# A change to a kernel

A Trainium2 kernel in raw Bass. Each change is traced through the code before it is run; then its result is given, and at the end why.

## The inputs

From the reference program:

~~~python
kernel_name = 'mk_adaln_d2_jaxref_r8_b175e1'
~~~

The reference program's inputs, by name, type and shape:

~~~text
L0_attn_x: float32 [16, 256, 128]
L0_attn_Wq: float32 [128, 128]
L0_attn_bq: float32 [128]
L0_attn_Wk: float32 [128, 128]
L0_attn_bk: float32 [128]
L0_attn_Wv: float32 [128, 128]
L0_attn_bv: float32 [128]
L0_attn_Wo: float32 [128, 128]
L0_attn_bo: float32 [128]
L0_attn_scale: float32 [1]
L0_ffn_router_weight: float32 [32, 128]
L0_ffn_e_score_bias: float32 [32]
L0_ffn_gate_up_proj: float32 [32, 128, 128]
L0_ffn_down_proj: float32 [32, 128, 64]
L0_ffn_shared_gate_w: float32 [128, 128]
L0_ffn_shared_up_w: float32 [128, 128]
L0_ffn_shared_down_w: float32 [128, 128]
L0_c: float32 [16, 128]
L0_wmod: float32 [128, 768]
L1_attn_qkv_w: float32 [384, 128]
L1_attn_qkv_b: float32 [384]
L1_attn_out_w: float32 [128, 128]
L1_attn_out_b: float32 [128]
L1_attn_gate_w: float32 [128, 128]
L1_attn_gate_b: float32 [128]
L1_attn_pos_bias: float32 [38, 16]
L1_attn_scale_embed: float32 [38, 8]
L1_attn_if_gain: float32 [16]
L1_ffn_Wr: float32 [128, 8]
L1_ffn_br: float32 [8]
L1_ffn_W1: float32 [8, 128, 128]
L1_ffn_b1: float32 [8, 128]
L1_ffn_W2: float32 [8, 128, 128]
L1_ffn_b2: float32 [8, 128]
L1_c: float32 [16, 128]
L1_wmod: float32 [128, 768]
~~~

## The kernel

This version passes the check below. Parts that the changes do not touch are left out, as marked.

~~~python
from contextlib import ExitStack
import numpy as np
import concourse.bass as bass
from concourse import mybir
ALU = mybir.AluOpType
ACT = mybir.ActivationFunctionType
AX_X = mybir.AxisListType.X
F32 = mybir.dt.float32
BF16 = mybir.dt.bfloat16
U32 = mybir.dt.uint32
P = 128
B, L, D = 16, 256, 128
T = B * L
NT = T // P
TB = L // P
H, HD = 16, 8
HJ, HG = 4, 4
E0, I0, TOP_K = 32, 64, 6
PAIRS = E0 // 2
E1 = 8
CAP = T // E1
# ... lines 22 to 38 left out
def shape_constants():
    freqs = (THETA ** (-np.arange(0, HD, 2, dtype=np.float32) / HD)).astype(np.float32)
    ang = np.arange(L, dtype=np.float32)[:, None] * freqs
    cos = np.repeat(np.cos(ang), 2, axis=1)
    sin = np.repeat(np.sin(ang), 2, axis=1)
    sin[:, 0::2] *= -1
    q, k = np.arange(P)[:, None], np.arange(P)[None, :]
    later = np.where(k > q, NEG, 0.0).astype(np.float32)
    masks = np.stack([np.tile(later[:, None], (1, 4, 1)), np.tile(later.T[:, None], (1, 4, 1))], 1)
    n = np.arange(L).reshape(TB, P).T[:, :, None]
    early = np.where(n < np.array(ORDER)[None, None, :], NEG, 0.0).astype(np.float32)
    pair = np.zeros((96, PAIRS, P), np.float32)
    for part in range(3):
        for e in range(E0):
            pair[32 * part + e, e // 2, 64 * (e % 2):64 * (e % 2) + 64] = 1
    return {
        "c_ident": np.eye(P, dtype=np.float32),
        "c_cos": np.repeat(cos.T, H, axis=0).astype(np.float32),
        "c_sin": np.repeat(sin.T, H, axis=0).astype(np.float32),
# ... lines 58 to 63 stand in the diff
    }
def build(nc, t, out):
    ctx = ExitStack()
    with ctx:
        def sb(name, shape, dt=F32):
            return ctx.enter_context(nc.sbuf_tensor(name, shape, dt))
        def sem(name):
            return ctx.enter_context(nc.semaphore(name))
        ps = ctx.enter_context(nc.psum_tensor("ps", [P, 8, 512], F32))
        s = {"out": out}
        s["ident"] = sb("ident", [P, P])
        s["identb"] = sb("identb", [P, P], BF16)
        s["x"] = sb("x", [P, NT, D])
# ... lines 77 to 84 left out
def load_stream(nc, s, t, ps, sb, sem):
    x, modT = s["x"], s["modT"]
    with ExitStack() as ctx:
# ... lines 88 to 92 left out
        loaded = ctx.enter_context(nc.semaphore("ls_loaded"))
# ... lines 94 to 98 left out
        def _(sp):
            sp.dma_start(cT[:], t["cT"]).then_inc(loaded, 16)
            sp.dma_start(wm[:], t["wmod"]).then_inc(loaded, 16)
            sp.dma_start(s["ident"][:], t["c_ident"]).then_inc(loaded, 16)
            sp.dma_start(x[:], t["L0_attn_x"].rearrange("b (k p) d -> p (b k) d", p=P)).then_inc(loaded, 16)
        @block.scalar
        def _(act):
            act.wait_ge(loaded, 64)
# ... lines 107 to 116 left out
        def _(v):
            c = Count()
            v.wait_ge(loaded, 64)
            nc.vector.tensor_copy(s["identb"][:], s["ident"][:]).then_inc(dve, c.up())
# ... lines 121 to 127 left out
            for layer in range(2):
                scales, gates = modT[:, layer, 1:6:3, :], modT[:, layer, 2:6:3, :]
                nc.vector.tensor_scalar(scales, scales, 1.0, None, ALU.add).then_inc(dve, c.up())
                nc.vector.tensor_scalar(g1[:, layer], gates, 0.0, 2.0, ALU.is_ge, ALU.mult).then_inc(dve, c.up())
                nc.vector.tensor_scalar(g2[:, layer], gates, -1.0, None, ALU.mult).then_inc(dve, c.up())
# ... lines 133 to 137 left out
                nc.vector.scalar_tensor_tensor(gates, g1[:, layer], -1.0, g2[:, layer], ALU.add, ALU.mult
# ... lines 139 to 157 left out
def attention0(nc, s, t, ps):
    x, modT, ident, identb = s["x"], s["modT"], s["ident"], s["identb"]
# ... lines 160 to 163 left out
    with ExitStack() as ctx:
        def sb(name, shape, dt=F32):
            return ctx.enter_context(nc.sbuf_tensor("a0_" + name, shape, dt))
        def sem(name):
            return ctx.enter_context(nc.semaphore("a0_" + name))
# ... lines 169 to 195 left out
        parts_d = nc.dram_tensor("a0_parts_d", [2 * 3, P, L], BF16).ap()
        nparts_d = nc.dram_tensor("a0_nparts_d", [H, 3, L], BF16).ap()
        loaded, cleared, masks_done = sem("loaded"), sem("cleared"), sem("masks_done")
# ... lines 199 to 207 left out
        d_full, d_read = sem("d_full"), sem("d_read")
# ... lines 209 to 224 left out
        def _(sp):
            sp.dma_start(w[:], t["a0_w"]).then_inc(loaded, 16)
            sp.dma_start(bcol[:], t["a0_b"]).then_inc(loaded, 16)
            sp.dma_start(bvrow[:], t["L0_attn_bv"].partition_broadcast(P)).then_inc(loaded, 16)
            sp.dma_start(scale[:], t["L0_attn_scale"].partition_broadcast(P)).then_inc(loaded, 16)
            sp.dma_start(cosk[:], t["c_cos"]).then_inc(loaded, 16)
            sp.dma_start(sink[:], t["c_sin"]).then_inc(loaded, 16)
            sp.dma_start(maskf[:], t["c_masks"]).then_inc(loaded, 16)
            sp.wait_ge(cleared, 2)
            def spread_parts(b):
# ... lines 235 to 238 left out
                for n, m in RUNS:
                    rows = slice(HD * n, HD * (n + m))
                    one = parts_d[TERMS[n][0]].rearrange("(d h) n -> d (h n)", h=H)
                    sp.dma_start(qs[rows, b.k % 3].rearrange("p h n -> p (h n)"),
                                 one.unsqueeze(0).to_broadcast([m, HD, H * L])).then_inc(spread, 16)
# ... lines 244 to 252 left out
        def _(pool):
            nc.gpsimd.memset(unit[:], 1.0).then_inc(cleared, 1)
            pool.wait_ge(cleared, 2)
            def rstd_of(b):
                pool.wait_ge(stats_done, b.x + 1)
                nc.gpsimd.tensor_tensor(rstd[:], mv[:, :, 1], s["eps"][:, 0:TB], ALU.add).then_inc(rstd_done, 1)
                pool.wait_ge(rstd_done, b.x * 2 + 1)
                nc.gpsimd.tensor_tensor(rstd[:], rstd[:], s["pm5"][:, 0:TB], ALU.pow).then_inc(rstd_done, 1)
            def split_parts(b):
                pool.wait_ge(rotated, b.x * 2 + 2)
                pool.wait_ge(a_read, b.x * A_STEPS + 3)
                nc.gpsimd.tensor_tensor(ra[:], ra[:], rb[:], ALU.add).then_inc(summed, 1)
                pool.wait_ge(summed, b.x * 4 + 1)
                hold(pool, stored, STORE, b, 0)
                nc.gpsimd.tensor_tensor(parts[:, :, 0, :], ra[:], unit[:].unsqueeze(2).to_broadcast([P, 2, L]), ALU.mult).then_inc(summed, 1)
# ... lines 268 to 270 left out
                nc.gpsimd.tensor_tensor(parts[:, :, 1, :], ra[:], unit[:].unsqueeze(2).to_broadcast([P, 2, L]), ALU.mult).then_inc(summed, 1)
# ... lines 272 to 278 left out
        def _(act):
# ... lines 280 to 282 left out
            def exps(g, n):
                def step(b):
# ... lines 285 to 288 left out
                    if n < 2:
                        dst, src = pr[:, g % 2, 2 * n:2 * n + 2, 0:L], ps[:, bank].rearrange("p (j n) -> p j n", j=2)
                    else:
                        dst, src = pr[:, g % 2, :, L:L + P], ps[:, bank].rearrange("p (j n) -> p j n", j=HJ)
                    nc.scalar.activation(dst, src, ACT.Exp).then_inc(exp_done, 1)
# ... lines 294 to 301 left out
            def turned(b):
                act.wait_ge(d_full, b.x * D_STEPS + 3)
                nc.scalar.activation(onT[:], ps[:, 7, 0:L], ACT.Copy).then_inc(d_read, 1)
            def projected(b):
                act.wait_ge(d_full, b.x * D_STEPS + 4)
# ... lines 307 to 314 left out
        def _(pe):
            pe.wait_ge(cleared, 2)
# ... lines 317 to 412 left out
            def turn_outputs(k):
                def step(b):
# ... lines 415 to 421 left out
                    mm.then_inc(d_full, 1)
                return step
            def turn_normal(b):
# ... lines 425 to 428 left out
                mm.then_inc(d_full, 1)
            def project_out(b):
                pe.wait_ge(d_read, b.x * D_STEPS + 3)
                nc.tensor.matmul(ps[:, 7, 0:L], w[:, 5, :], onT[:], start=True, stop=True).then_inc(d_full, 1)
            def turn_back(b):
# ... lines 434 to 436 left out
                mm.then_inc(d_full, 1)
# ... lines 438 to 448 left out
        def _(v):
            nc.vector.memset(ks[32:TOP + 3], 1.0).then_inc(cleared, 1)
            v.wait_ge(loaded, 112)
# ... lines 452 to 476 left out
            def rotate(which):
                def step(b):
# ... lines 479 to 482 left out
                    nc.vector.scalar_tensor_tensor(ra[:, which, :], ps[:, 6, 0:L], bcol[:, 2 * which:2 * which + 1],
                                                   cs[:], ALU.add, ALU.mult).then_inc(rotated, 1)
                    nc.vector.scalar_tensor_tensor(rb[:, which, :], ps[:, 6, L:2 * L],
                                                   bcol[:, 2 * which + 1:2 * which + 2], sn[:],
                                                   ALU.add, ALU.mult).then_inc(a_read, 1)
# ... lines 488 to 495 left out
            def maxima(g, n):
                def step(b):
                    v.wait_ge(m_full, b.x * UN + 3 * g + n + 1)
                    bank = ps[:, (3 * g + n) % 2]
                    if n < 2:
                        dst, src = nmax[:, b.k % 3, 1, 2 * n:2 * n + 2, g], bank.rearrange("p (j n) -> p j n", j=2)
                    else:
                        dst, src = nmax[:, b.k % 3, 0, :, g], bank.rearrange("p (j n) -> p j n", j=HJ)
                    nc.vector.tensor_reduce(dst, src, AX_X, ALU.max, negate=True).then_inc(m_read, 1)
# ... lines 505 to 519 left out
            def divide(k):
                def step(b):
                    oT = ps[:, 7].rearrange("p (g j r) -> p g j r", g=HG, j=HJ)
                    v.wait_ge(d_full, b.x * D_STEPS + 1 + k)
# ... lines 524 to 532 left out
            def residual(b):
                v.wait_ge(d_full, b.x * D_STEPS + 5)
                xs = x[:, bass.ds(b.x * TB, TB), :]
# ... lines 536 to 543 left out
def experts0(nc, s, t, ps):
    x, modT, ident = s["x"], s["modT"], s["ident"]
    NI, K, UNITS = T // MT, MT // P, PAIRS + 1
    HALVES = MT // L
    with ExitStack() as ctx:
        def sb(name, shape, dt=F32):
            return ctx.enter_context(nc.sbuf_tensor("e0_" + name, shape, dt))
        def sem(name):
            return ctx.enter_context(nc.semaphore("e0_" + name))
        wg, wu, wd = sb("wg", [P, UNITS, P]), sb("wu", [P, UNITS, P]), sb("wd", [P, UNITS, D])
        wr = sb("wr", [P, E0])
# ... lines 555 to 567 left out
        loaded, setup = sem("loaded"), sem("setup")
# ... lines 569 to 594 left out
        def _(sp):
            for dst, name in ((wg, "e0_wg"), (wu, "e0_wu"), (wd, "e0_wd"), (wr, "e0_wr"), (pairf, "c_pair")):
                sp.dma_start(dst[:], t[name]).then_inc(loaded, 16)
            sp.dma_start(bias[:], t["L0_ffn_e_score_bias"].partition_broadcast(P)).then_inc(loaded, 16)
        @block.gpsimd
        def _(pool):
            def rstd_of(b):
                pool.wait_ge(stats_done, b.x + 1)
                nc.gpsimd.tensor_tensor(rstd[:], mv[:, :, 1], s["eps"][:, 0:K], ALU.add).then_inc(rstd_done, 1)
# ... lines 604 to 634 left out
        def _(pe):
# ... lines 636 to 675 left out
            def turn_tokens(b):
# ... lines 677 to 679 left out
                for k in range(K):
                    mm = nc.tensor.transpose(ps[:, 1, k * P:(k + 1) * P], y[:, k, :], ident[:])
                mm.then_inc(a_full, 1)
            def route(b):
                pe.wait_ge(a_read, b.x * A + 1)
                for k in range(K):
                    mm = nc.tensor.matmul(ps[:, 1, k * E0:(k + 1) * E0], hT[:, b.k % 2, k * P:(k + 1) * P], wr[:],
                                          start=True, stop=True)
                mm.then_inc(a_full, 1)
            def turn_weights(b):
                pe.wait_ge(a_read, b.x * A + 2)
                pe.wait_ge(comb_done, b.x + 1)
                for k in range(K):
                    mm = nc.tensor.transpose(ps[0:E0, 1, k * P:(k + 1) * P], sel[:, k, :], ident[:])
# ... lines 694 to 697 left out
        def _(v):
            v.wait_ge(loaded, 96)
# ... lines 700 to 702 left out
            wide = [P, K, E0]
            lg = ps[:, 1, 0:K * E0].rearrange("p (k e) -> p k e", e=E0)
            def statistics(b):
                for k in range(K):
                    nc.vector.bn_stats(stat[:, k, :], x[:, bass.ds(b.x * K + k, 1), :].rearrange("p a d -> p (a d)")
                                       ).then_inc(dve, 1)
            def moments(b):
                v.wait_ge(dve, b.x * DVE + 4)
                hold(v, a_read, A, b, 0)
                nc.vector.tensor_copy(cb[:], modT[:, 0, 4, bass.ds(b.x * HALVES, HALVES)])
                nc.vector.tensor_copy(sbb[:], modT[:, 0, 3, bass.ds(b.x * HALVES, HALVES)])
# ... lines 714 to 716 left out
            def normalise(b):
                v.wait_ge(rstd_done, b.x * 2 + 2)
                for k in range(K):
                    n = nc.vector.tensor_scalar(y[:, k, :], x[:, bass.ds(b.x * K + k, 1), :].rearrange("p a d -> p (a d)"),
                                                mv[:, k, 0:1], rstd[:, k:k + 1], ALU.subtract, ALU.mult)
                n.then_inc(y_done, 1)
            def logits(b):
# ... lines 724 to 727 left out
                nc.vector.tensor_tensor(ex[:], lg, mx[:].unsqueeze(2).to_broadcast(wide), ALU.subtract
# ... lines 729 to 731 left out
            def softmax(b):
                c = Count(b.x * DVE + 5)
                v.wait_ge(exp_done, b.x + 1)
                nc.vector.tensor_reduce(den[:], ex[:], AX_X, ALU.add).then_inc(dve, c.up())
# ... lines 736 to 738 left out
                nc.vector.tensor_tensor(rw[:], ex[:], den[:].unsqueeze(2).to_broadcast(wide), ALU.mult
                                        ).then_inc(dve, c.up())
                v.wait_ge(dve, c.now())
                nc.vector.tensor_tensor(cor[:, :, 0:E0], rw[:], bias[:].unsqueeze(1).to_broadcast(wide), ALU.add
# ... lines 743 to 757 left out
            def chosen(b):
# ... lines 759 to 762 left out
                nc.vector.tensor_tensor(sel[:], sel[:], rw[:], ALU.mult).then_inc(dve, c.up())
                v.wait_ge(dve, c.now())
                nc.vector.tensor_reduce(den[:], sel[:], AX_X, ALU.add).then_inc(dve, c.up())
            def weights(b):
# ... lines 767 to 772 left out
                nc.vector.tensor_tensor(sel[:], sel[:], den[:].unsqueeze(2).to_broadcast(wide), ALU.mult
# ... lines 774 to 790 left out
            def hidden(u):
                def step(b):
# ... lines 793 to 796 left out
                    if u == 0:
                        nc.vector.tensor_tensor(hm[:, par], sg[:, par], ps[:, 4 + par], ALU.mult).then_inc(up_done, 1)
# ... lines 799 to 801 left out
                    nc.vector.tensor_tensor(up[:, par], sg[:, par], ps[:, 4 + par], ALU.mult).then_inc(up_done, 1)
                    v.wait_ge(up_done, b.x * UNITS + u + 1)
                    nc.vector.tensor_tensor(hm[:, par], up[:, par], ps[:, 6 + par], ALU.mult).then_inc(hidden_done, 1)
                return step
            def gate(b):
                hold(v, sum_read, 1, b, 0)
                nc.vector.tensor_copy(gb[:], modT[:, 0, 5, bass.ds(b.x * HALVES, HALVES)]).then_inc(gate_done, 1)
            def residual(b):
                v.wait_ge(o_full, b.x + 1)
                xs = x[:, bass.ds(b.x * K, K), :]
                nc.vector.tensor_tensor(xs, xs, ps[:, 1, :].rearrange("p (k d) -> p k d", d=D), ALU.add
                                        ).then_inc(o_read, 1)
            run(v, between([hidden(u) for u in range(UNITS)],
                           [(0, "A", statistics), (1, "A", moments), (2, "A", normalise), (3, "O", residual),
                            (6, "A", logits), (8, "A", softmax), (9, "A", top_eight), (10, "A", replace_six),
                            (11, "A", chosen), (12, "A", weights), (14, "A", split_first), (15, "A", split_rest),
                            (16, "U", gate)]))
def experts1(nc, s, t, ps):
    x, modT, ident = s["x"], s["modT"], s["ident"]
# ... lines 821 to 826 stand in the diff
            return ctx.enter_context(nc.sbuf_tensor("e1_" + name, shape, dt))
        def sem(name):
            return ctx.enter_context(nc.semaphore("e1_" + name))
        w1, w2 = sb("w1", [P, E1, D]), sb("w2", [P, E1, D])
        b1, b2 = sb("b1", [P, E1]), sb("b2", [P, E1, D])
        wr, br = sb("wr", [P, E1]), sb("br", [P, E1])
# ... lines 833 to 839 stand in the diff
        ex, oh, pick = sb("ex", [P, KG, E1]), sb("oh", [P, KG, E1]), sb("pick", [P, KG, E1])
        gate = sb("gate", [P, NT])
# ... lines 842 to 853 stand in the diff
        stats_done, rstd_done, y_done = sem("stats_done"), sem("rstd_done"), sem("y_done")
        t_full, h_done, l_full, b_full = sem("t_full"), sem("h_done"), sem("l_full"), sem("b_full")
# ... lines 856 to 898 stand in the diff
                pool.wait_ge(stats_done, g + 1)
                nc.gpsimd.tensor_tensor(rstd[:], mv[:, :, 1], s["eps"][:, 0:1].to_broadcast([P, KG]), ALU.add
                                        ).then_inc(rstd_done, 1)
                pool.wait_ge(rstd_done, g * 2 + 1)
                nc.gpsimd.tensor_tensor(rstd[:], rstd[:], s["pm5"][:, 0:1].to_broadcast([P, KG]), ALU.pow
                                        ).then_inc(rstd_done, 1)
            def scatter(g):
                pool.wait_ge(slot_done, g + 1)
                pool.wait_ge(hg_done, g + 1)
                if g == 0:
# ... lines 909 to 915 stand in the diff
            for g in range(NG):
# ... lines 917 to 929 stand in the diff
                act.wait_ge(t_full, g + 1)
                if g >= 2:
                    act.wait_ge(b_full, g - 1)
                for k in range(BG):
                    b = g * BG + k
                    a = nc.scalar.activation(hT[:, g % 2, k * L:(k + 1) * L], ps[:, k // 2, (k % 2) * L:(k % 2 + 1) * L],
# ... lines 936 to 940 left out
            def take_slots(e):
                act.wait_ge(xT_full, e + 1)
                if e >= 2:
                    act.wait_ge(u_full, e - 1)
                nc.scalar.activation(xT[:, e % 2], ps[:, e % 2], ACT.Copy).then_inc(xT_done, 1)
            def hidden(e):
                act.wait_ge(u_full, e + 1)
# ... lines 948 to 954 stand in the diff
                exps(g)
                if g + 2 < NG:
                    modulate(g + 2)
            for e in range(E1 + 1):
                if e < E1:
                    take_slots(e)
# ... lines 961 to 963 left out
        def _(pe):
            def turn_tokens(g):
# ... lines 966 to 968 left out
                for k in range(KG):
                    mm = nc.tensor.transpose(ps[:, k // 4, (k % 4) * P:(k % 4 + 1) * P], y[:, k, :], ident[:])
                mm.then_inc(t_full, 1)
            def route(g):
# ... lines 973 to 975 left out
                for k in range(KG):
                    mm = nc.tensor.matmul(ps[:, 4, k * E1:(k + 1) * E1], hT[:, g % 2, k * P:(k + 1) * P], wr[:],
                                          start=True, stop=True)
                mm.then_inc(l_full, 1)
            def turn_hidden(g):
                if g >= 1:
                    pe.wait_ge(hg_done, g)
                for k in range(KG):
                    mm = nc.tensor.transpose(ps[:, 2 + k // 4, (k % 4) * P:(k % 4 + 1) * P],
                                             hT[:, g % 2, k * P:(k + 1) * P], ident[:])
                mm.then_inc(b_full, 1)
            def count(g):
                pe.wait_ge(chosen, g + 1)
                if g >= 1:
                    pe.wait_ge(slot_done, g)
                nc.tensor.matmul(ps[:, 5, 0:KG * E1], upto[:], ohb[:].rearrange("p k e -> p (k e)"),
                                 start=True, stop=False)
# ... lines 993 to 1003 stand in the diff
                if e >= 2:
                    pe.wait_ge(hid_done, e - 1)
                nc.tensor.matmul(ps[:, 2 + e % 2, :], w1[:, e, :], xT[:, e % 2], start=True, stop=True
                                 ).then_inc(u_full, 1)
# ... lines 1008 to 1014 stand in the diff
                mm.then_inc(d_full, 1)
            pe.wait_ge(setup, 1)
            nc.tensor.transpose(ps[0:B, 7, 0:D], modT[:, 1, 5, :], ident[:]).then_inc(gbT_full, 1)
            turn_tokens(0)
            route(0)
# ... lines 1020 to 1026 left out
            for e in range(E1 + 2):
                if e < E1:
                    turn_slots(e)
                if 1 <= e < E1 + 1:
# ... lines 1031 to 1034 left out
        def _(v):
            c, cs = Count(), Count()
            wide = [P, KG, E1]
            def normalise(g):
# ... lines 1039 to 1047 left out
                for k in range(KG):
                    n = nc.vector.tensor_scalar(y[:, k, :], x[:, g * KG + k, :],
                                                mv[:, k, 0:1], rstd[:, k:k + 1], ALU.subtract, ALU.mult)
                n.then_inc(y_done, 1)
            def choose(g):
                gt = gate[:, g * KG:(g + 1) * KG]
                v.wait_ge(l_full, g + 1)
                nc.vector.tensor_tensor(lg[:], ps[:, 4, 0:KG * E1].rearrange("p (k e) -> p k e", e=E1),
                                        br[:].unsqueeze(1).to_broadcast(wide), ALU.add).then_inc(lg_read, 1)
# ... lines 1057 to 1059 left out
                nc.vector.tensor_tensor(ex[:], lg[:], mx[:].unsqueeze(2).to_broadcast(wide), ALU.subtract
                                        ).then_inc(logits_done, 1)
                v.wait_ge(exp_done, g + 1)
                nc.vector.tensor_reduce(den[:], ex[:], AX_X, ALU.add).then_inc(dve, c.up())
# ... lines 1064 to 1066 left out
                nc.vector.tensor_tensor(ex[:], ex[:], den[:].unsqueeze(2).to_broadcast(wide), ALU.mult
# ... lines 1068 to 1071 left out
                nc.vector.tensor_tensor(oh[:], ex[:], gt.unsqueeze(2).to_broadcast(wide), ALU.is_equal
                                        ).then_inc(dve, c.up())
                v.wait_ge(dve, c.now())
                nc.vector.tensor_tensor(oh[:], oh[:], rank[:].unsqueeze(1).to_broadcast(wide), ALU.mult
# ... lines 1076 to 1079 left out
                nc.vector.tensor_tensor(ohx[:, :, 1:].rearrange("p e k -> p k e"), oh[:],
                                        mx[:].unsqueeze(2).to_broadcast(wide), ALU.is_equal).then_inc(dve, c.up())
# ... lines 1082 to 1084 left out
                nc.vector.tensor_copy(ohb[:], ohx[:, :, 1:].rearrange("p e k -> p k e")).then_inc(dve, c.up())
                nc.vector.tensor_tensor_scan(seen[:].rearrange("p e k -> p (e k)"), keep[:].rearrange("p e k -> p (e k)"),
                                             ohx[:].rearrange("p e k -> p (e k)"), 0.0, ALU.mult, ALU.add
                                             ).then_inc(dve, c.up())
                v.wait_ge(dve, c.now())
                nc.vector.tensor_copy(seenb[:], seen[:, :, 0:KG].rearrange("p e k -> p k e")).then_inc(chosen, 1)
# ... lines 1091 to 1100 stand in the diff
                pos = ps[:, 5, 0:KG * E1].rearrange("p (k e) -> p k e", e=E1)
                nc.vector.scalar_tensor_tensor(oh[:], pos, float(CAP), ohx[:, :, 1:].rearrange("p e k -> p k e"),
                                               ALU.is_lt, ALU.mult).then_inc(dve, c.up())
                nc.vector.tensor_tensor(pick[:], pos, base[:].unsqueeze(1).to_broadcast(wide), ALU.add
                                        ).then_inc(dve, c.up())
                v.wait_ge(dve, c.now())
                nc.vector.tensor_tensor(pick[:], pick[:], oh[:], ALU.mult).then_inc(dve, c.up())
                v.wait_ge(dve, c.now())
                nc.vector.tensor_reduce(slotf[:], pick[:], AX_X, ALU.add).then_inc(dve, c.up())
# ... lines 1110 to 1116 stand in the diff
            for e in range(E1):
                nc.vector.memset(rank[:, e:e + 1], float(E1 - e))
                nc.vector.memset(base[:, e:e + 1], float(CAP * e) - FAR).then_inc(dve, c.up())
# ... lines 1120 to 1126 stand in the diff
            v.wait_ge(gbT_full, 1)
            nc.vector.tensor_copy(gbT[:], ps[0:B, 7, 0:D]).then_inc(gbT_done, 1)
            normalise(1)
            for g in range(NG):
                choose(g)
                weigh(g)
# ... lines 1133 to 1157 stand in the diff
    NU = len(UNITS)
    GUNITS = [NU - 3, NU - 2]
    VUNITS = [u for u in range(NU) if u not in GUNITS]
    NG, NV = len(GUNITS), len(VUNITS)
    RING = NU - 1
    W = NO * H
    WK = -(-W // 64) * 64
    INV = float(1.0 / np.sqrt(np.float32(HD)))
    assert NU % 2 == 0
    with ExitStack() as ctx:
        def sb(name, shape, dt=F32):
            return ctx.enter_context(nc.sbuf_tensor("a1_" + name, shape, dt))
        def sem(name):
            return ctx.enter_context(nc.semaphore("a1_" + name))
# ... lines 1172 to 1199 left out
        loaded, setup = sem("loaded"), sem("setup")
# ... lines 1201 to 1203 left out
        d_full, d_read = sem("d_full"), sem("d_read")
# ... lines 1205 to 1208 left out
        biased, max_done, shifted = sem("biased"), sem("max_done"), sem("shifted")
        exp_done = sem("exp_done")
        pv_full, pv_read = sem("pv_full"), sem("pv_read")
        added = sem("added")
# ... lines 1213 to 1217 left out
        def shift(pad, b, o0, n):
            a = pad[:, b.k % 3, PAD - ORDER[o0]:PAD - ORDER[o0] + L]
            return bass.AP(tensor=a.tensor, offset=a.offset, ap=[list(a.ap[0]), [1, n], [1, L]])
# ... lines 1221 to 1239 left out
        def _(sp):
            for dst, name in ((w, "a1_w"), (bcol, "a1_b"), (ifg, "a1_ifg"), (emb, "a1_emb"), (headsum, "c_headsum"),
                              (early, "c_early")):
                sp.dma_start(dst[:], t[name]).then_inc(loaded, 16)
            sp.dma_start(pbr[:], t["a1_pb"].partition_broadcast(P)).then_inc(loaded, 16)
        @block.gpsimd
        def _(pool):
# ... lines 1247 to 1250 left out
            def rstd_of(b):
                pool.wait_ge(stats_done, b.x + 1)
                nc.gpsimd.tensor_tensor(rstd[:], mv[:, :, 1], s["eps"][:, 0:TB], ALU.add).then_inc(rstd_done, 1)
                pool.wait_ge(rstd_done, b.x * 2 + 1)
                nc.gpsimd.tensor_tensor(rstd[:], rstd[:], s["pm5"][:, 0:TB], ALU.pow).then_inc(rstd_done, 1)
            def products(u):
                def step(b):
                    pool.wait_ge(a_read, b.x * A + 2)
                    hold(pool, qk_full, 1, b, 0)
                    for o0, n in runs(UNITS[u]):
                        m = nc.gpsimd.tensor_tensor(prod[:, o0:o0 + n, :],
                                                    q[:, b.k % 3].unsqueeze(1).to_broadcast([P, n, L]),
                                                    shift(kp, b, o0, n), ALU.mult)
                    m.then_inc(prod_g, 1)
                return step
            def add(u):
                def step(b):
                    a = acc[:, b.k % 3]
                    if u < NU:
                        n = len(UNITS[u])
                        pool.wait_ge(pv_read, b.x * NU + u + 1)
                        hold(pool, added, NU + 1, b, u - 1)
                        nc.gpsimd.tensor_tensor(a[:, 0:n], a[:, 0:n], yv[:, (u - 1) % RING, 0:n], ALU.add
                                                ).then_inc(added, 1)
                    else:
                        pool.wait_ge(added, b.x * (NU + 1) + NU - 1)
                        nc.gpsimd.tensor_tensor(a[:, 0:2], a[:, 0:2], a[:, 2:4], ALU.add).then_inc(added, 1)
                        pool.wait_ge(added, b.x * (NU + 1) + NU)
                        nc.gpsimd.tensor_tensor(a[:, 0], a[:, 0], a[:, 1], ALU.add).then_inc(added, 1)
                return step
            run(pool, [("Q", products(GUNITS[0]))] + [("V", add(1)), ("A", rstd_of), ("V", add(2)),
                 ("V", add(3)), ("Q", products(GUNITS[1]))] + [("V", add(u)) for u in range(4, NU + 1)])
        @block.scalar
        def _(act):
# ... lines 1285 to 1312 left out
            def exps(u):
                def step(b):
                    act.wait_ge(shifted, b.x + 1)
                    rows = slice(UNITS[u][0] * H, (UNITS[u][-1] + 1) * H)
                    nc.scalar.activation(pe8[:, :, rows, :],
                                         lg[:].rearrange("p (k w) -> p k w", k=TB)[:, :, rows].unsqueeze(3)
                                         .to_broadcast([P, TB, len(UNITS[u]) * H, HD]), ACT.Exp).then_inc(exp_done, 1)
                return step
            def projected(b):
                act.wait_ge(d_full, b.x * DD + 1)
# ... lines 1323 to 1329 left out
        def _(pe):
# ... lines 1331 to 1380 left out
            def turn_exps(u):
                def step(b):
                    hold(pe, pv_read, NU, b, u - 1)
                    pe.wait_ge(exp_done, b.x * NU + u + 1)
                    for n, o in enumerate(UNITS[u]):
                        for k in range(TB):
                            row = pe8[:, k, o * H:(o + 1) * H, :].rearrange("p h d -> p (h d)")
# ... lines 1388 to 1399 left out
            def project_out(b):
# ... lines 1401 to 1404 left out
                nc.tensor.matmul(ps[:, 7, 0:L], w[:, 4, :], og[:], start=True, stop=True).then_inc(d_full, 1)
            def turn_back(b):
# ... lines 1407 to 1409 left out
                mm.then_inc(d_full, 1)
            run(pe, [("V", turn_exps(0)), ("V", turn_exps(1)), ("Q", head_sums(2)), ("V", turn_exps(2)),
                     ("Q", head_sums(7)), ("V", turn_exps(3)), ("Q", head_sums(3)), ("V", turn_exps(4)),
                     ("D", project_out), ("Q", head_sums(4)), ("V", turn_exps(5)), ("D", turn_back),
# ... lines 1414 to 1419 left out
        def _(v):
            v.wait_ge(loaded, 112)
# ... lines 1422 to 1460 left out
            def logits(b):
# ... lines 1462 to 1470 left out
                nc.vector.tensor_tensor(lg[:], lg[:], pb[:].rearrange("p k w -> p (k w)"), ALU.add
                                        ).then_inc(biased, 1)
            def softmax_shift(b):
                byoffset = lg[:].rearrange("p (k o h) -> p k o h", h=H, k=TB)
                v.wait_ge(biased, b.x + 1)
# ... lines 1476 to 1482 left out
            def weighted(u):
                def step(b):
# ... lines 1485 to 1487 left out
                    dst = yv[:, (u - 1) % RING] if u else acc[:, b.k % 3]
# ... lines 1489 to 1498 left out
            def reciprocals(b):
# ... lines 1500 to 1502 left out
                nc.vector.tensor_copy(denw[:].rearrange("p k (h d) -> p k h d", d=HD),
                                      den[:].unsqueeze(3).to_broadcast([P, TB, H, HD])).then_inc(den_done, 1)
            def gate_over_sums(b):
                v.wait_ge(r_full, b.x + 1)
                v.wait_ge(gs_done, b.x + 1)
                nc.vector.tensor_tensor(gs[:, b.k % 3], gs[:, b.k % 3], ps[:, 7, 0:L], ALU.mult).then_inc(r_read, 1)
            def gated(b):
                v.wait_ge(added, b.x * (NU + 1) + NU + 1)
# ... lines 1511 to 1513 left out
                nc.vector.tensor_tensor(og[:], acc[:, b.k % 3, 0], gs[:, b.k % 3], ALU.mult).then_inc(og_done, 1)
            def residual(b):
                v.wait_ge(d_full, b.x * DD + 2)
                xs = x[:, bass.ds(b.x * TB, TB), :]
# ... lines 1518 to 1576 left out
~~~

## The check

Each version is built for the chip and then run in the instruction-level simulator with its race detector on. The run must end, and the outputs must be finite and agree with the reference within bounds. A version can fail by a data race, a semaphore race, a deadlock, NaN or inf, wrong values, a read of memory that it has not written, or a refusal by the build. The simulator fills memory that was never written with NaN and refuses most reads of bytes that still belong to an earlier tile.

## Change 1, to the kernel above

~~~diff
--- before.py
+++ after.py
@@ -58,6 +58,7 @@
         "c_masks": masks,
         "c_early": early,
         "c_pair": pair,
+        "c_tok": (np.arange(NT)[None, :] * P + np.arange(P)[:, None]).astype(np.float32),
         "c_upto": np.triu(np.ones((P, P), np.float32)),
         "c_headsum": np.pad(np.kron(np.eye(H, dtype=np.float32), np.ones((HD, 1), np.float32)),
                             ((0, 0), (3 * H, 3 * H))),
@@ -821,6 +822,7 @@
     NG, KG = 4, 8
     BG = KG // TB
     SL = CAP // P
+    TOK, ROW = D, 2 * D + 1
     FAR = float(1 << 16)
     with ExitStack() as ctx:
         def sb(name, shape, dt=F32):
@@ -833,7 +835,8 @@
         rank, base = sb("rank", [P, E1]), sb("base", [P, E1])
         uptof, upto, ones = sb("uptof", [P, P]), sb("upto", [P, P], BF16), sb("ones", [P, P], BF16)
         gbT, gbB = sb("gbT", [B, D]), sb("gbB", [P, NT, D])
-        gate2 = sb("gate2", [P, NT, D])
+        tokf, tok = sb("tokf", [P, NT]), sb("tok", [P, E1, SL], U32)
+        empty = sb("empty", [P, TOK + 1])
         stat, mv, rstd = sb("stat", [P, KG, 6]), sb("mv", [P, KG, 2]), sb("rstd", [P, KG])
         y, hT = sb("y", [P, KG, D]), sb("hT", [P, 2, KG * P])
         lg, mx, den = sb("lg", [P, KG, E1]), sb("mx", [P, KG]), sb("den", [P, KG])
@@ -842,12 +845,10 @@
         ohx, keep, seen = sb("ohx", [P, E1, KG + 1]), sb("keep", [P, E1, KG + 1]), sb("seen", [P, E1, KG + 1])
         ohb, seenb = sb("ohb", [P, KG, E1], BF16), sb("seenb", [P, KG, E1], BF16)
         slotf, slot = sb("slotf", [P, KG]), sb("slot", [P, NT], U32)
-        hg = sb("hg", [P, NT, D])
-        back = sb("back", [P, NT, D])
-        xs, xT = sb("xs", [P, 4, SL, D]), sb("xT", [P, 2, CAP])
-        hid, ys = sb("hid", [P, 2, CAP]), sb("ys", [P, 4, SL, D])
-        xs_d = nc.dram_tensor("e1_xs_d", [E1 * CAP, D], F32).ap()
-        ys_d = nc.dram_tensor("e1_ys_d", [E1 * CAP, D], F32).ap()
+        rows = sb("rows", [P, NT, ROW])
+        xs, xT = sb("xs", [P, E1, SL, ROW]), sb("xT", [P, 2, CAP])
+        hid, ys = sb("hid", [P, 2, CAP]), sb("ys", [P, E1, SL, D])
+        xs_d = nc.dram_tensor("e1_xs_d", [E1 * CAP, ROW], F32).ap()
         gb_d = nc.dram_tensor("e1_gb_d", [B, D], F32).ap()
         loaded, setup, cleared, zeroed = sem("loaded"), sem("setup"), sem("cleared"), sem("zeroed")
         gbT_full, gbT_done, gb_stored, gb_loaded = sem("gbT_full"), sem("gbT_done"), sem("gb_stored"), sem("gb_loaded")
@@ -856,43 +857,34 @@
         lg_read, logits_done, exp_done, chosen = sem("lg_read"), sem("logits_done"), sem("exp_done"), sem("chosen")
         counted, slot_done, hg_done = sem("counted"), sem("slot_done"), sem("hg_done")
         scattered, dve, dve_s = sem("scattered"), sem("dve"), sem("dve_s")
-        xs_in = [sem(f"xs_in{e}") for e in range(4)]
+        xs_in = [sem(f"xs_in{e}") for e in range(E1)]
         xT_full, xT_done, u_full, hid_done = sem("xT_full"), sem("xT_done"), sem("u_full"), sem("hid_done")
-        d_full, ys_done = sem("d_full"), sem("ys_done")
-        ys_out = [sem(f"ys_out{e}") for e in range(4)]
-        gathered = [sem(f"gathered{i}") for i in range(8)]
-        scaled, x_done, out_done = sem("scaled"), sem("x_done"), sem("out_done")
+        d_full, biased, ys_done = sem("d_full"), sem("biased"), sem("ys_done")
+        x_out, added = sem("x_out"), sem("added")
         block = ctx.enter_context(nc.Block())
         def row(e):
             return slice(e * CAP, (e + 1) * CAP)
         @block.sync
         def _(sp):
-            for dst, name in ((wr, "L1_ffn_Wr"), (uptof, "c_upto"), (b1, "e1_b1"), (w1, "e1_w1"), (w2, "e1_w2")):
+            for dst, name in ((wr, "L1_ffn_Wr"), (uptof, "c_upto"), (tokf, "c_tok"), (b1, "e1_b1"), (w1, "e1_w1"),
+                              (w2, "e1_w2")):
                 sp.dma_start(dst[:], t[name]).then_inc(loaded, 16)
             sp.dma_start(br[:], t["L1_ffn_br"].partition_broadcast(P)).then_inc(loaded, 16)
             sp.dma_start(b2[:].rearrange("p e d -> p (e d)"),
                          t["L1_ffn_b2"].rearrange("e d -> (e d)").partition_broadcast(P)).then_inc(loaded, 16)
             sp.wait_ge(cleared, 1)
-            sp.dma_start(xs_d.rearrange("(k p) d -> p k d", p=P), back[:]).then_inc(zeroed, 16)
+            sp.dma_start(xs_d.rearrange("(k p) w -> p k w", p=P)[:, :, 0:TOK + 1],
+                         empty[:].unsqueeze(1).to_broadcast([P, NT, TOK + 1])).then_inc(zeroed, 16)
             sp.wait_ge(gbT_done, 1)
             sp.dma_start(gb_d, gbT[:]).then_inc(gb_stored, 16)
             sp.wait_ge(gb_stored, 16)
             for k in range(TB):
                 sp.dma_start(gbB[:].rearrange("p (b k) d -> p k b d", k=TB)[:, k],
                              gb_d.partition_broadcast(P)).then_inc(gb_loaded, 16)
+            sp.dma_start(s["out"].rearrange("b (k p) d -> p (b k) d", p=P), x[:]).then_inc(x_out, 16)
             sp.wait_ge(scattered, NT * 16)
             for e in range(E1):
-                if e >= 4:
-                    sp.wait_ge(xT_full, e - 3)
-                sp.dma_start(xs[:, e % 4], xs_d[row(e)].rearrange("(k p) d -> p k d", p=P)).then_inc(xs_in[e % 4], 16)
-            for e in range(E1):
-                sp.wait_ge(ys_done, e + 1)
-                sp.dma_start(ys_d[row(e)].rearrange("(k p) d -> p k d", p=P), ys[:, e % 4]).then_inc(ys_out[e % 4], 16)
-            out = s["out"].rearrange("b (k p) d -> p (b k) d", p=P)
-            for i in range(8):
-                sp.wait_ge(x_done, i + 1)
-                sp.dma_start(out[:, 4 * i:4 * i + 4], x[:, 4 * i:4 * i + 4]).then_inc(out_done, 16)
-            sp.wait_ge(out_done, 8 * 16)
+                sp.dma_start(xs[:, e], xs_d[row(e)].rearrange("(k p) w -> p k w", p=P)).then_inc(xs_in[e], 16)
         @block.gpsimd
         def _(pool):
             def rstd_of(g):
@@ -909,7 +901,7 @@
                     pool.wait_ge(zeroed, 16)
                 for k in range(g * KG, (g + 1) * KG):
                     nc.gpsimd.indirect_dma_start(
-                        xs_d, bass.IndirectOffsetOnAxis(ap=slot[:, k:k + 1], axis=0), hg[:, k, :], None,
+                        xs_d, bass.IndirectOffsetOnAxis(ap=slot[:, k:k + 1], axis=0), rows[:, k, :], None,
                         bounds_check=E1 * CAP - 1, oob_is_err=False).then_inc(scattered, 16)
             rstd_of(0)
             rstd_of(1)
@@ -917,13 +909,15 @@
                 if g + 2 < NG:
                     rstd_of(g + 2)
                 scatter(g)
-            for e in range(4):
-                pool.wait_ge(ys_out[e], 32)
-            pool.wait_ge(zeroed, 16)
-            for k in range(NT):
-                nc.gpsimd.indirect_dma_start(
-                    back[:, k, :], None, ys_d, bass.IndirectOffsetOnAxis(ap=slot[:, k:k + 1], axis=0),
-                    bounds_check=E1 * CAP - 1, oob_is_err=False).then_inc(gathered[k // 4], 16)
+            pool.wait_ge(x_out, 16)
+            out = s["out"].rearrange("b l d -> (b l) d")
+            for e in range(E1):
+                pool.wait_ge(ys_done, e + 1)
+                for k in range(SL):
+                    nc.gpsimd.indirect_dma_start(
+                        out, bass.IndirectOffsetOnAxis(ap=tok[:, e, k:k + 1], axis=0), ys[:, e, k, :], None,
+                        bounds_check=T - 1, oob_is_err=False, compute_op=ALU.add).then_inc(added, 16)
+            pool.wait_ge(added, NT * 16)
         @block.scalar
         def _(act):
             def modulate(g):
@@ -948,7 +942,7 @@
                 if e >= 2:
                     act.wait_ge(d_full, e - 1)
                 nc.scalar.activation(hid[:, e % 2], ps[:, 2 + e % 2], ACT.Relu, bias=b1[:, e:e + 1]).then_inc(hid_done, 1)
-            act.wait_ge(loaded, 112)
+            act.wait_ge(loaded, 128)
             modulate(0)
             modulate(1)
             for g in range(NG):
@@ -993,11 +987,11 @@
                 nc.tensor.matmul(ps[:, 5, 0:KG * E1], ones[:], seenb[:].rearrange("p k e -> p (k e)"),
                                  start=False, stop=True).then_inc(counted, 1)
             def turn_slots(e):
-                pe.wait_ge(xs_in[e % 4], 16 * (e // 4 + 1))
+                pe.wait_ge(xs_in[e], 16)
                 if e >= 2:
                     pe.wait_ge(xT_done, e - 1)
                 for k in range(SL):
-                    mm = nc.tensor.transpose(ps[:, e % 2, k * P:(k + 1) * P], xs[:, e % 4, k, :], ident[:])
+                    mm = nc.tensor.transpose(ps[:, e % 2, k * P:(k + 1) * P], xs[:, e, k, 0:D], ident[:])
                 mm.then_inc(xT_full, 1)
             def up(e):
                 pe.wait_ge(xT_done, e + 1)
@@ -1008,7 +1002,7 @@
             def down(e):
                 pe.wait_ge(hid_done, e + 1)
                 if e >= 2:
-                    pe.wait_ge(ys_done, e - 1)
+                    pe.wait_ge(biased, e - 1)
                 for k in range(SL):
                     mm = nc.tensor.matmul(ps[:, 6 + e % 2, k * P:(k + 1) * P], hid[:, e % 2, k * P:(k + 1) * P],
                                           w2[:, e, :], start=True, stop=True)
@@ -1091,10 +1085,14 @@
                 nc.vector.tensor_copy(ohx[:, :, 0], seen[:, :, KG]).then_inc(dve, c.up())
             def weigh(g):
                 v.wait_ge(b_full, g + 1)
+                if g == 0:
+                    v.wait_ge(gb_loaded, 32)
                 for k in range(2):
                     at = slice(g * KG + 4 * k, g * KG + 4 * k + 4)
-                    n = nc.vector.tensor_tensor(hg[:, at, :], ps[:, 2 + k, :].rearrange("p (k d) -> p k d", d=D),
-                                                gate[:, at].unsqueeze(2).to_broadcast([P, 4, D]), ALU.mult)
+                    wide = gate[:, at].unsqueeze(2).to_broadcast([P, 4, D])
+                    nc.vector.tensor_tensor(rows[:, at, TOK + 1:], gbB[:, at], wide, ALU.mult)
+                    n = nc.vector.tensor_tensor(rows[:, at, 0:D], ps[:, 2 + k, :].rearrange("p (k d) -> p k d", d=D),
+                                                wide, ALU.mult)
                 n.then_inc(hg_done, 1)
             def place(g):
                 v.wait_ge(counted, g + 1)
@@ -1110,7 +1108,8 @@
                 v.wait_ge(dve, c.now())
                 nc.vector.tensor_scalar(slot[:, g * KG:(g + 1) * KG], slotf[:], FAR, None, ALU.add
                                         ).then_inc(slot_done, 1)
-            nc.vector.memset(back[:], 0.0).then_inc(cleared, 1)
+            nc.vector.memset(empty[:, 0:D], 0.0)
+            nc.vector.memset(empty[:, D:], float(T)).then_inc(cleared, 1)
             nc.vector.memset(ones[:], 1.0)
             nc.vector.memset(ohx[:], 0.0)
             nc.vector.memset(keep[:], 1.0)
@@ -1120,7 +1119,8 @@
             v.wait_ge(dve, c.now())
             nc.vector.memset(keep[:, :, 0], 0.0).then_inc(dve, c.up())
             v.wait_ge(dve, c.now())
-            v.wait_ge(loaded, 112)
+            v.wait_ge(loaded, 128)
+            nc.vector.tensor_copy(rows[:, :, TOK], tokf[:])
             nc.vector.tensor_copy(upto[:], uptof[:]).then_inc(setup, 1)
             v.wait_ge(setup, 1)
             normalise(0)
@@ -1133,25 +1133,14 @@
                 if g + 2 < NG:
                     normalise(g + 2)
                 place(g)
-            v.wait_ge(gb_loaded, 32)
-            for i in range(8):
-                at = slice(4 * i, 4 * i + 4)
-                n = nc.vector.tensor_tensor(gate2[:, at], gbB[:, at], gate[:, at].unsqueeze(2).to_broadcast([P, 4, D]),
-                                            ALU.mult)
-            n.then_inc(scaled, 1)
             for e in range(E1):
+                v.wait_ge(xs_in[e], 16)
+                nc.vector.tensor_copy(tok[:, e], xs[:, e, :, TOK])
                 v.wait_ge(d_full, e + 1)
-                if e >= 4:
-                    v.wait_ge(ys_out[e % 4], 16)
-                nc.vector.tensor_tensor(ys[:, e % 4], ps[:, 6 + e % 2, :].rearrange("p (k d) -> p k d", d=D),
-                                        b2[:, e].unsqueeze(1).to_broadcast([P, SL, D]), ALU.add).then_inc(ys_done, 1)
-            v.wait_ge(scaled, 1)
-            for i in range(8):
-                at = slice(4 * i, 4 * i + 4)
-                v.wait_ge(gathered[i], 64)
-                nc.vector.tensor_tensor(back[:, at], back[:, at], gate2[:, at], ALU.mult).then_inc(scaled, 1)
-                v.wait_ge(scaled, 2 + i)
-                nc.vector.tensor_tensor(x[:, at], x[:, at], back[:, at], ALU.add).then_inc(x_done, 1)
+                nc.vector.tensor_tensor(ys[:, e], ps[:, 6 + e % 2, :].rearrange("p (k d) -> p k d", d=D),
+                                        b2[:, e].unsqueeze(1).to_broadcast([P, SL, D]), ALU.add).then_inc(biased, 1)
+                v.wait_ge(biased, e + 1)
+                nc.vector.tensor_tensor(ys[:, e], ys[:, e], xs[:, e, :, TOK + 1:], ALU.mult).then_inc(ys_done, 1)
 def attention1(nc, s, t, ps):
     x, modT, ident = s["x"], s["modT"], s["ident"]
     UNITS = [list(range(a, min(a + 4, NO))) for a in range(0, NO, 4)]
~~~

### Trace

1. Hunks in order.
- `c_tok`: a [P, NT] float table with value k*128+p.
- `TOK, ROW = D, 2*D+1`: 128 and 257.
- Buffers: `gate2`, `hg`, `back` go; `tokf`, `tok`, `empty` [P,129], `rows` [P,32,257] come; `xs` becomes [P,8,4,257], `ys` [P,8,4,128]; `xs_d` becomes [4096,257]; `ys_d` goes.
- Semaphores: `xs_in` grows to 8; `biased`, `x_out`, `added` come; `ys_out`, `gathered`, `scaled`, `x_done`, `out_done` go.
- sync: loads `c_tok`, clears columns 0:129 of `xs_d`, stores x to `out`, loads xs for eight experts.
- gpsimd: scatters `rows`; later scatters `ys` into `out` with `compute_op=ALU.add`.
- act: loaded 128. PE: `xs_in[e]`, operand `0:D`, `biased` guard.
- vector: `weigh` writes two parts of `rows`, two memsets fill `empty`, the token column is copied, and the tail makes tok, the bias add and the gate product.

2. Do the `loaded` counts agree? The name list has six entries, plus br and b2: 8 x 16 = 128. Act and vector wait for 128, and PE goes through `setup`. They agree.

3. Space: removed are 3 x 16384 + 2 x 8192 = 65536 bytes per partition. Added are 32896 (`rows`) + 32896 (`xs`) + 16384 (`ys`) + 128 + 128 + 516 = 82948. The large remaining pieces are x 16 KiB, gbB 16, hT 8, w1 and w2 8, y, b2, xT and hid 4 each. About 150 KiB in all is far from the roughly 208 KiB usable.

4. `empty` and the clearing DMA. `memset(empty[:, 0:D], 0.0)` and `memset(empty[:, D:], float(T))` cover 129 columns; the second carries `cleared`, later in the same vector queue. `sp.wait_ge(cleared, 1)` precedes the DMA. The destination is `[:, :, 0:TOK + 1]`, [P,32,129], and the source is broadcast to the same shape. Columns 129 to 256 of `xs_d` are not touched by this DMA. This is kept for step 8.

5. `weigh`. In trip g=0, `v.wait_ge(gb_loaded, 32)` needs sync to pass `gbT_done`, which vector raises before `normalise(1)` and the loop. PE raises `gbT_full` after `setup`, before any wait on routing. There is no cycle. k=0 handles tokens 0:4 and k=1 handles 4:8, into `rows[:, at, 129:257]` (128 wide) and `rows[:, at, 0:128]`. PSUM banks 2 and 3 are read as before by one operand each. The name `wide` is local to `weigh`, so `choose` and `place` keep the list. `hg_done` is on the last write. The column `rows[:, :, TOK]` is written after `loaded` 128 and before `setup`, long before the first scatter. Thus all 257 columns of `rows` are written before `pool.wait_ge(hg_done, g + 1)` passes.

6. Scatter into `xs_d`. `zeroed` 16 is awaited at g=0; 32 scatters give 512, which is `NT * 16` on sync. Each kept token has its own slot. A dropped token has oh=0, slot = FAR = 65536 > 4095, and is skipped. The order of clearing, scattering and loading is closed by `zeroed` and `scattered`.

7. Output path. `x_out` is stored by sync and awaited by gpsimd before any accumulate; x itself has no writer left in this phase. Row k*128+p matches the store's layout `(b k)`. Accumulate is allowed only on the GpSimd path, and it is issued there. The Trainium skill's DMA page warns that an accumulate beside another access of the same bytes loses updates and that indices in one DMA must be unique. Each token has one expert and one slot, so valid indices are distinct over all 32 DMAs; empty slots carry 4096 > `T - 1` and are skipped. `added` totals 8 x 4 x 16 = 512 = `NT * 16`. `tok[:, e]` is written on vector ahead of the instructions leading to `ys_done`, which gpsimd awaits, and it is never rewritten.

8. Are columns 129:257 of every `xs_d` row written before sync reads them? The writers of `xs_d` are the clearing DMA (columns 0:129) and the scatters (full rows, occupied slots only). Sync then issues `sp.dma_start(xs[:, e], xs_d[row(e)]...)`, four full rows of 257 per partition. There are 8 x 512 = 4096 slots for 4096 tokens. A slot stays empty whenever any expert gets more than 512 tokens, since the excess goes nowhere and another expert has fewer. Only an exact 512 for every expert would fill all rows, which a learned-style router on drawn inputs will not give. So the load reads 128 floats of never-written DRAM for each empty slot, filled with NaN.

9. How far does it travel? PE takes only `xs[:, e, k, 0:D]`, so the transpose does not mix these in. `tok` takes only column 128, set to 4096. Then `tensor_tensor(ys[:, e], ys[:, e], xs[:, e, :, TOK + 1:], ALU.mult)` reads the unwritten gates and makes NaN in the empty slots' `ys`. Those rows have index 4096 and are not added to `out`, so the final output would be finite if the run got that far. The stated check, however, names both a read of unwritten memory and NaN on the way. The earlier version cleared the full width of `xs_d` from `back`, so no such read existed there.

10. PE and vector tail. For e=2, `down` writes bank 6 after `biased` 1, which is e=0's read; for e=7 it needs `biased` 6, expert 5's read of bank 7. Correct. The product waits `biased` e+1 before re-reading `ys`. `xs` and `ys` have eight slots, so no reuse guard is missing with `ys_out` gone. Vector's wait on `xs_in[e]` comes after all `place` calls, so scatters can finish; no deadlock.

11. Values: (down + b2) * (gate * gb) added to x equals the former expression up to rounding.

12. Weighing: synchronisation, counts, space and arithmetic hold. The one fault is the read of `xs_d` columns 129:257 for empty slots, met first at the load into `xs`, then as NaN in the gate multiply. It does not depend on schedule, only on imbalance, which is nearly certain. The doubt is whether the checker objects to NaN that is later discarded, and whether it names the read or the NaN. The forecast is a failure by reading never-written memory.

Verdict before the run: it reads memory that it has not written, or goes out of bounds (chance of passing: 30 in 100).

### Result

The version produced NaN or inf.

~~~text
NonfiniteError: e1_xs_d has 26368 nan elements, 20.038910505836576%
~~~

## Trying a fix

Step 8 found this: 131584 elements, the total the percentage implies, is one expert's 512 rows of 257 in `e1_xs_d`; 26368 NaN is 206 empty slots times the 128 gate columns. The clearing DMA must cover `ROW` columns, so `empty` needs zero gates too.

~~~diff
--- before.py
+++ after.py
@@ -837,5 +837,5 @@
         gbT, gbB = sb("gbT", [B, D]), sb("gbB", [P, NT, D])
         tokf, tok = sb("tokf", [P, NT]), sb("tok", [P, E1, SL], U32)
-        empty = sb("empty", [P, TOK + 1])
+        empty = sb("empty", [P, ROW])
         stat, mv, rstd = sb("stat", [P, KG, 6]), sb("mv", [P, KG, 2]), sb("rstd", [P, KG])
         y, hT = sb("y", [P, KG, D]), sb("hT", [P, 2, KG * P])
@@ -874,6 +874,6 @@
                          t["L1_ffn_b2"].rearrange("e d -> (e d)").partition_broadcast(P)).then_inc(loaded, 16)
             sp.wait_ge(cleared, 1)
-            sp.dma_start(xs_d.rearrange("(k p) w -> p k w", p=P)[:, :, 0:TOK + 1],
-                         empty[:].unsqueeze(1).to_broadcast([P, NT, TOK + 1])).then_inc(zeroed, 16)
+            sp.dma_start(xs_d.rearrange("(k p) w -> p k w", p=P),
+                         empty[:].unsqueeze(1).to_broadcast([P, NT, ROW])).then_inc(zeroed, 16)
             sp.wait_ge(gbT_done, 1)
             sp.dma_start(gb_d, gbT[:]).then_inc(gb_stored, 16)
@@ -1110,5 +1110,6 @@
                                         ).then_inc(slot_done, 1)
             nc.vector.memset(empty[:, 0:D], 0.0)
-            nc.vector.memset(empty[:, D:], float(T)).then_inc(cleared, 1)
+            nc.vector.memset(empty[:, TOK + 1:], 0.0)
+            nc.vector.memset(empty[:, TOK:TOK + 1], float(T)).then_inc(cleared, 1)
             nc.vector.memset(ones[:], 1.0)
             nc.vector.memset(ohx[:], 0.0)
~~~

Every row of `xs_d` now starts with zero data, token 4096 and zero gates, so the load into `xs` and the product into `ys` are finite. The three memsets are disjoint, `cleared` stays on the last, and no count changes. `empty` grows by 512 bytes per partition. The remaining risk is the accumulating scatter into `out`, which the first fault stopped short of; its waits and distinct tokens look sound, so a pass is likelier. Chance of passing: 80 in 100.

The patched version passed the check.

The run passed, so the full-width clear removes the NaN, and the accumulating scatter into `out`, unreached before, agrees with the reference; the patched version was not run on a chip. The patch cures the read of unwritten bytes, adds no wait and keeps all of the change but its narrow clear. Its cost is 128 more cleared columns per row, one more memset and 512 bytes of `empty` per partition. The three hunks were tested only together.

## Why change 1 failed

The deciding rule comes with the check: memory never written holds NaN, and a plain DMA load of it, as of `xs_d` here, fails the version even where the value is later discarded. Before the change the clear from `back` covered the full width `D` of `xs_d`.

By the code the output on a chip would not be harmed. Stale gates meet only the elementwise multiply into their own `ys` rows, which carry token 4096 and are skipped by `bounds_check=T - 1`.

The trace in hindsight. Step 8 decided the case: it listed both writers of `xs_d` and set "columns 0:129" against a load of 257. The forecast named the event as a read of never-written memory, while the checker reports the same event as NaN found in `e1_xs_d`, the source of the load that step 12 put first.

Two doubts are settled: the router leaves slots empty, and the checker does object to NaN that would later be discarded. Step 8's remark on "a learned-style router" was a guess about the drawn inputs, which the count bears out. Its sentence that an exact 512 for every expert would fill all rows is false by the printed lines. `c_upto` keeps the diagonal, so `pos` counts the token itself and starts at 1, and the test `pos` below `CAP` keeps at most 511 tokens per expert. The first row of each expert is then never scattered to, so the load would read unwritten gates even with balanced experts, and the words "only on imbalance" in step 12 are false too. The pass of the patched version showed no second fault, in line with steps 7 and 10 on the output path and the vector tail.

To carry over. When a scatter's row gets extra columns and some slots may stay empty, compare the width of the pre-clear with the width of the later load, column range by column range. Then follow the uncleared columns to their last reader to see whether a chip's output depends on them.
